# Last batch block: how many embedding fields use the one-hot matmul lookup, and the runs that evacuate them

A Trainium2 kernel in raw Bass, reviewed for correctness before it was run.

## The reference

~~~python
import numpy as np
import jax
import jax.numpy as jnp
def _softmax(x, axis=-1):
    return jax.nn.softmax(x, axis=axis)
def _gelu(x):
    return jax.nn.gelu(x, approximate=True)
def _silu(x):
    return jax.nn.silu(x)
def _sigmoid(x):
    return jax.nn.sigmoid(x)
def _layernorm(x, axis=-1, eps=1e-05):
    m = jnp.mean(x, axis=axis, keepdims=True)
    v = jnp.var(x, axis=axis, keepdims=True)
    return (x - m) / jnp.sqrt(v + eps)
def _scatter_add(tgt, idx, src, axis=0):
    return tgt.at[idx].add(src)
def _segment_sum(src, seg, n):
    return jax.ops.segment_sum(src, seg, n)
kernel_name = 'mk_dlrm_tower_d1_rec_r8_2d8ee4'
def setup_inputs(seed: int=0):
    np.random.seed(seed)
    _w = jnp.asarray
    def _rec_inputs():
        import jax
        import jax.numpy as jnp
        _tk = jax.random.key(seed)
        dense_ctx = jax.random.normal(jax.random.fold_in(_tk, 190), (2048, 16), jnp.float32)
        ids = jnp.stack([jax.random.randint(jax.random.fold_in(_tk, 200 + f), (2048,), 0, v, jnp.int32) for f, v in enumerate([12500, 1250, 1250, 125000, 1000, 1250, 12500, 1000, 12500, 125000, 1000, 12500, 1250, 1000, 125000, 1000])], axis=1)
        tbl_0 = 0.05 * jax.random.normal(jax.random.fold_in(_tk, 500 + 0), (12500, 16), jnp.float32)
        tbl_1 = 0.05 * jax.random.normal(jax.random.fold_in(_tk, 500 + 1), (1250, 16), jnp.float32)
        tbl_2 = 0.05 * jax.random.normal(jax.random.fold_in(_tk, 500 + 2), (1250, 16), jnp.float32)
        tbl_3 = 0.05 * jax.random.normal(jax.random.fold_in(_tk, 500 + 3), (125000, 16), jnp.float32)
        tbl_4 = 0.05 * jax.random.normal(jax.random.fold_in(_tk, 500 + 4), (1000, 16), jnp.float32)
        tbl_5 = 0.05 * jax.random.normal(jax.random.fold_in(_tk, 500 + 5), (1250, 16), jnp.float32)
        tbl_6 = 0.05 * jax.random.normal(jax.random.fold_in(_tk, 500 + 6), (12500, 16), jnp.float32)
        tbl_7 = 0.05 * jax.random.normal(jax.random.fold_in(_tk, 500 + 7), (1000, 16), jnp.float32)
        tbl_8 = 0.05 * jax.random.normal(jax.random.fold_in(_tk, 500 + 8), (12500, 16), jnp.float32)
        tbl_9 = 0.05 * jax.random.normal(jax.random.fold_in(_tk, 500 + 9), (125000, 16), jnp.float32)
        tbl_10 = 0.05 * jax.random.normal(jax.random.fold_in(_tk, 500 + 10), (1000, 16), jnp.float32)
        tbl_11 = 0.05 * jax.random.normal(jax.random.fold_in(_tk, 500 + 11), (12500, 16), jnp.float32)
        tbl_12 = 0.05 * jax.random.normal(jax.random.fold_in(_tk, 500 + 12), (1250, 16), jnp.float32)
        tbl_13 = 0.05 * jax.random.normal(jax.random.fold_in(_tk, 500 + 13), (1000, 16), jnp.float32)
        tbl_14 = 0.05 * jax.random.normal(jax.random.fold_in(_tk, 500 + 14), (125000, 16), jnp.float32)
        tbl_15 = 0.05 * jax.random.normal(jax.random.fold_in(_tk, 500 + 15), (1000, 16), jnp.float32)
        _rk = jax.random.fold_in(_tk, 7)
        r_x0 = -0.000233584 + 0.999828 * jax.random.normal(jax.random.fold_in(_rk, 101), (2048, 39, 16), jnp.float32)
        W_top1 = 0.0606339 * jax.random.normal(jax.random.fold_in(_tk, 801), (272, 512), jnp.float32)
        W_top2 = 0.0441942 * jax.random.normal(jax.random.fold_in(_tk, 802), (512, 256), jnp.float32)
        W_top3 = 0.0625 * jax.random.normal(jax.random.fold_in(_tk, 803), (256, 1), jnp.float32)
        b_top1 = jnp.zeros((512,), jnp.float32)
        b_top2 = jnp.zeros((256,), jnp.float32)
        return (dense_ctx, ids, tbl_0, tbl_1, tbl_2, tbl_3, tbl_4, tbl_5, tbl_6, tbl_7, tbl_8, tbl_9, tbl_10, tbl_11, tbl_12, tbl_13, tbl_14, tbl_15, r_x0, W_top1, b_top1, W_top2, b_top2, W_top3)
    dense_ctx, ids, tbl_0, tbl_1, tbl_2, tbl_3, tbl_4, tbl_5, tbl_6, tbl_7, tbl_8, tbl_9, tbl_10, tbl_11, tbl_12, tbl_13, tbl_14, tbl_15, r_x0, W_top1, b_top1, W_top2, b_top2, W_top3 = _rec_inputs()
    def _L0_rec_setup():
        import jax, jax.numpy as jnp
        import numpy as np
        B, S, F, D, K = (1024, 16, 39, 16, 16)
        key = jax.random.key(seed)
        k1, k2, k3, k4, k5 = jax.random.split(key, 5)
        xl = jax.random.normal(k1, (B, S, D), dtype=jnp.float32)
        x0 = jax.random.normal(k2, (B, F, D), dtype=jnp.float32)
        w = jnp.broadcast_to(jnp.eye(D, dtype=jnp.float32), (K, D, D)) + 0.02 * jax.random.normal(k3, (K, D, D), dtype=jnp.float32)
        alpha = jnp.ones((S * F, K), dtype=jnp.float32) + 0.02 * jax.random.normal(k4, (S * F, K), dtype=jnp.float32)
        hv = jnp.ones((K, D, 1), dtype=jnp.float32) + 0.02 * jax.random.normal(k5, (K, D, 1), dtype=jnp.float32)
        return {'xl': xl, 'x0': x0, 'w': w, 'alpha': alpha, 'hv': hv}
    _L0_rec_all = _L0_rec_setup()
    _L0_rec_in = {k: v for k, v in _L0_rec_all.items() if k in ('w', 'alpha', 'hv')}
    del _L0_rec_all
    return {'dense_ctx': dense_ctx, 'ids': ids, 'tbl_0': tbl_0, 'tbl_1': tbl_1, 'tbl_2': tbl_2, 'tbl_3': tbl_3, 'tbl_4': tbl_4, 'tbl_5': tbl_5, 'tbl_6': tbl_6, 'tbl_7': tbl_7, 'tbl_8': tbl_8, 'tbl_9': tbl_9, 'tbl_10': tbl_10, 'tbl_11': tbl_11, 'tbl_12': tbl_12, 'tbl_13': tbl_13, 'tbl_14': tbl_14, 'tbl_15': tbl_15, 'r_x0': r_x0, 'W_top1': W_top1, 'b_top1': b_top1, 'W_top2': W_top2, 'b_top2': b_top2, 'W_top3': W_top3, 'L0_rec_w': _L0_rec_in['w'], 'L0_rec_alpha': _L0_rec_in['alpha'], 'L0_rec_hv': _L0_rec_in['hv']}
def reference(dense_ctx, ids, tbl_0, tbl_1, tbl_2, tbl_3, tbl_4, tbl_5, tbl_6, tbl_7, tbl_8, tbl_9, tbl_10, tbl_11, tbl_12, tbl_13, tbl_14, tbl_15, r_x0, W_top1, b_top1, W_top2, b_top2, W_top3, L0_rec_w, L0_rec_alpha, L0_rec_hv):
    import jax
    import jax.numpy as jnp
    def _L0_rec_ref(xl, x0, w, alpha, hv):
        import jax, jax.numpy as jnp
        import numpy as np
        B, S, F, D, K = (1024, 16, 39, 16, 16)
        b, s, d = xl.shape
        f = x0.shape[1]
        A = jnp.repeat(x0, s, axis=1)
        Bm = jnp.repeat(xl, f, axis=2).reshape(b, s * f, d)
        out = jnp.einsum('bnh,bnd,nk,khd,kd->bkh', A, Bm, alpha, w, hv[..., 0])
        return out
    e = jnp.stack([tbl_0[ids[:, 0]], tbl_1[ids[:, 1]], tbl_2[ids[:, 2]], tbl_3[ids[:, 3]], tbl_4[ids[:, 4]], tbl_5[ids[:, 5]], tbl_6[ids[:, 6]], tbl_7[ids[:, 7]], tbl_8[ids[:, 8]], tbl_9[ids[:, 9]], tbl_10[ids[:, 10]], tbl_11[ids[:, 11]], tbl_12[ids[:, 12]], tbl_13[ids[:, 13]], tbl_14[ids[:, 14]], tbl_15[ids[:, 15]]], axis=1)
    z = _L0_rec_ref(e, r_x0, L0_rec_w, L0_rec_alpha, L0_rec_hv)
    z = z.reshape(z.shape[0], -1)
    h = jnp.concatenate([z, dense_ctx], axis=1)
    h = jnp.maximum(h @ W_top1 + b_top1, 0.0)
    h = jnp.maximum(h @ W_top2 + b_top2, 0.0)
    y = h @ W_top3
    return y
_drawn_inputs = setup_inputs
def setup_inputs(seed=0):
    import zlib
    import numpy as np
    out = dict(_drawn_inputs(seed))
    spreads = {'b_top1': (0.0, 0.1), 'b_top2': (0.0, 0.1)}
    factors = {}
    for name, (base, spread) in spreads.items():
        noise = np.random.default_rng([zlib.crc32(name.encode()), seed]).standard_normal(out[name].shape)
        drawn = base * np.exp(spread * noise) if base else spread * noise
        out[name] = jnp.asarray(drawn.astype(out[name].dtype))
    for name, factor in factors.items():
        out[name] = (out[name] * factor).astype(out[name].dtype)
    return out
~~~

## The kernel before

This version passed the check below.

Parts that the change does not touch are left out, as marked.

~~~python
from contextlib import ExitStack
import concourse.bass as bass
from concourse import mybir
B, F, S, D, K = 2048, 39, 16, 16, 16
P = 128
HB = 256
NH = B // HB
CH = 2 * HB
NCH = B // CH
UNITS = 2 * ((F + 7) // 8)
BT = CH // P
NT = B // P
FT = (F + 7) // 8
HP = D // 2
QH = HP // 2
CW = 8
ZW = 2 * K
H1, H2 = 512, 256
VOCAB = [12500, 1250, 1250, 125000, 1000, 1250, 12500, 1000, 12500, 125000, 1000, 12500, 1250, 1000, 125000, 1000]
TP = 125
HOT = [4, 1, 2, 5, 12, 7, 10, 13, 15]
N_FIRST = 4
N_LAST = 7
KT = {f: VOCAB[f] // TP for f in HOT}
KT_AT = {f: sum(KT[g] for g in HOT[:n]) for n, f in enumerate(HOT)}
KT_ALL = sum(KT.values())
PACKS = [HOT[:N_FIRST], HOT[N_FIRST:]]
TABLE_LOADS = [[(0, 112), (112, TP)], [(0, TP)]]
PACK_K = [sum(KT[f] for f in pack) for pack in PACKS]
SIZES = [(0, 1, 8), (1, 5, 10), (5, 9, 8)]
assert all(KT[f] == size for lo, hi, size in SIZES for f in HOT[lo:hi])
SIZE_OF = {f: n for n, (lo, hi, _) in enumerate(SIZES) for f in HOT[lo:hi]}
SUMS = [[1, 2, 4, 5], [7, 10, 13, 12, 15]]
SUM_RUNS = [[(0, 2, 2, 3)], [(0, 3, 1, 3), (3, 2, 1, 3)]]
LAST_RUNS = [SUM_RUNS[0], [(0, 2, 1, 3), (3, 1, 1, 1)]]
SUM_W = 5 * D
def end_hot(n):
    return N_LAST if n == NH - 1 else len(HOT)
def hot_with(k, lo, hi):
    having = [j for j in range(lo, hi) if KT[HOT[j]] > k]
    assert having == list(range(having[0], having[-1] + 1))
    return having[0], having[-1] + 1
UH = FT
UNIT_OF = [0, 1, 4, 2, 3]
FILL_OF = [0, 0, 1, 2, 2]
FILL_STEPS = [[0, 1], [2], [3, 4]]
FILL_BLOCKS = [[0, 1], [4], [2, 3]]
X_TILES = 3
STEP_TILE = [0, 0, 1, 2, 2]
LAST_STEP = [1, 2, 4]
TILE_LOADS = [1, 2, 1]
TILE_ROWS = [32, 16, 32]
TILE_AT = [0, 64, 32]
X_ROWS = sum(TILE_ROWS)
NX = 5
NPROD = 4
NPLANE = 9
Y_TILES, QT = 4, 32
GATHERED = [[[f for f in fs if f not in HOT[:end_hot(n)]] for fs in ([0, 1, 2, 3, 4, 5, 6], [13, 14, 15], [7, 8, 9, 10, 11, 12])] for n in range(NH)]
FILL_PACK = [max([p for p, pack in enumerate(PACKS[:2]) for f in pack if f < top]) for top in (7, 16, 16)]
def _windows():
    found = []
    for ft in range(FT):
        fs = range(8 * ft, min(8 * ft + 8, F))
        found.append(next((base, inner) for base in range(S * D) for inner in range(4, 9)
                          if all(0 <= 256 * f // F - (base + 13 * (f % 8 // 2) + inner * (f % 2))
                                 and (256 * f + 255) // F - (base + 13 * (f % 8 // 2) + inner * (f % 2)) < CW
                                 for f in fs)))
    return found
WINDOWS = _windows()
def window_start(f):
    base, inner = WINDOWS[f // 8]
    return base + 13 * (f % 8 // 2) + inner * (f % 2)
EC = max(window_start(f) for f in range(8 * FT)) + CW
assert max(window_start(f) for f in range(16)) + CW <= 7 * D and min(window_start(f) for f in range(32, F)) >= 13 * D
AT_IDENT, AT_H_MASK, AT_K_MASK, AT_ROW = 0, P, 3 * P, 3 * P + K
N_CONSTS = AT_ROW + len(SIZES)
STEPS = UH * NH
BEFORE = -1
PLANES = {}
for _lo, _hi in [(0, N_FIRST), (N_FIRST, len(HOT))]:
    for _k in range(max(KT[f] for f in HOT[_lo:_hi])):
        PLANES.setdefault(BEFORE, []).append((0, *hot_with(_k, _lo, _hi), _k))
PLANES[0] = [PLANES[BEFORE].pop()]
KEEPS = {}
for _n in range(1, NH):
    _steps = range(1, 3) if _n == 1 else range(4, 7) if _n == 2 else range(7, 11) if _n == 3 else range(UH * (_n - 1) - 4, UH * (_n - 1) + 1)
    _most = max(KT.values())
    for _k in range(_most):
        PLANES.setdefault(_steps[_k * len(_steps) // _most], []).append((_n, *hot_with(_k, 0, end_hot(_n)), _k))
    KEEPS[_steps[-1] + (1 if _n == 1 else 2)] = _n
ALL_PLANES = [plane for s in sorted(PLANES) for plane in PLANES[s]]
PLANE_AT = {(n, lo, k): at for at, (n, lo, hi, k) in enumerate(ALL_PLANES)}
PLANES_BY = {n: max(at for at, plane in enumerate(ALL_PLANES) if plane[0] == n) + 1 for n in range(NH)}
FIRST_PLANES = sum(n == 0 and lo < N_FIRST for n, lo, hi, k in ALL_PLANES)
def kept_at(n, p):
    return p + 1 if n == 0 else n + 2
PE_IDS = 4
JOBS = {BEFORE: [("ids", n, j) for n in range(2) for j in range(0, len(HOT), 2)]}
for _n in range(2, PE_IDS):
    for _j in range(0, len(HOT), 2):
        JOBS.setdefault(2 * _n - 3 + _j // 5, []).append(("ids", _n, _j))
FIRST_JOBS = N_FIRST // 2
IDS_JOBS = (len(HOT) + 1) // 2
for _n in range(NH):
    for _t, _job in [(0, ("l1", _n, 0)), (1, ("l1", _n, 1)), (2, ("l2", _n, 0)), (4, ("l2", _n, 1)), (5, ("l3", _n, 0))]:
        JOBS.setdefault(min(UH * (_n + 1) + _t, STEPS), []).append(_job)
for _s in range(UH, STEPS + 1):
    JOBS.get(_s, []).sort(key=lambda job: job[1])
ALL_JOBS = [job for s in sorted(JOBS) for job in JOBS[s]]
JOB_AT = {job: n for n, job in enumerate(ALL_JOBS)}
def last_ids(n):
    return max(JOB_AT[job] for job in JOB_AT if job[:2] == ("ids", n))
IDLE_TURNS = {(0, 1): 4, (0, 2): 10, (1, 0): 10}
CONTRACTS = {2: [0, 1], 3: [2], 4: [3], 5: [4]}
for _n in range(1, NH):
    CONTRACTS[UH * _n + 3] = [UH * _n, UH * _n + 1, UH * _n + 2]
    CONTRACTS[UH * _n + 5] = [UH * _n + 3, UH * _n + 4]
GATHERS_AFTER = [-1, 1, 2]
IDS_REL = {UH * (n - 1) - 7: n for n in range(PE_IDS, NH)}
def x0_loads(tile):
    return sum(TILE_LOADS[was % X_TILES] for was in range(tile % NX, tile + 1, NX))
CB = 8
CW1, CX = H1 // CB, B // CB
def program(nc, t):
    fp32, bf16, fp16, i32 = mybir.dt.float32, mybir.dt.bfloat16, mybir.dt.float16, mybir.dt.int32
    ALU, ACT = mybir.AluOpType, mybir.ActivationFunctionType
    AX = mybir.AxisListType
    ctx = ExitStack()
    with ctx:
        def sb(name, shape, dt):
            return ctx.enter_context(nc.sbuf_tensor(name, shape, dt))
        def sem(name):
            return ctx.enter_context(nc.semaphore(name))
        banks = [ctx.enter_context(nc.psum_tensor(f"bank{n}", [P, 512], fp32)) for n in range(8)]
        win_bank, o_bank, z_bank, t_bank = banks[0:3], banks[3:5], banks[5], banks[6:8]
        consts = sb("consts", [P, N_CONSTS], fp32)
        ident = consts[:, AT_IDENT:AT_IDENT + P]
        h8_mask = consts[:, AT_H_MASK:AT_H_MASK + 2]
        h4_mask = sb("h4_mask", [P, 2], fp32)
        k_mask = consts[:, AT_K_MASK:AT_K_MASK + K]
        alpha = sb("alpha", [P, FT, K], fp32)
        row_of = sb("row_of", [P, len(SIZES)], fp32)
        id8 = sb("id8", [len(HOT), len(HOT)], fp32)
        alpha_r = sb("alpha_r", [P, 2, FT, K], fp32)
        alpha_p = sb("alpha_p", [P, FT, 3, 3 * K], bf16)
        w_hv = sb("w_hv", [P, 2, D + 1], fp32)
        v_dk = sb("v_dk", [P, 2, D], fp32)
        v_diag = sb("v_diag", [P, 2, 2 * P], fp32)
        m_w = sb("m_w", [P, UH, 2 * P], fp32)
        table = sb("table", [TP, KT_ALL, D], fp32)
        parts = sb("parts", [TP, KT_ALL, 3, D], bf16)
        ids_all = sb("ids_all", [P, NT, S], i32)
        ids_half = sb("ids_half", [len(HOT), B], fp16)
        pick = sb("pick", [len(HOT), len(HOT)], fp16)
        ids_b = sb("ids_b", [P, 2, len(HOT), HB], fp16)
        onehot = sb("onehot", [TP, NPLANE, len(HOT), HB], bf16)
        e = sb("e", [P, NT, EC], fp32)
        e_cols = sb("e_cols", [P, 2, 2, UH * P], fp32)
        x0 = sb("x0", [P, NX, HP * HB], fp32)
        warm = sb("warm", [P, 2], fp32)
        prod = sb("prod", [P, NPROD, HP * HB], fp32)
        spare = prod[:].rearrange("p a c -> p (a c)")
        n_win = FT * D // 2 * P // 2
        at_win = 2 * HP * HB
        windows_c = spare[:, at_win:at_win + n_win].bitcast(bf16).rearrange("p (g d c) -> p g d c", g=FT, d=D // 2)
        assert at_win + n_win <= NPROD * HP * HB
        first_rest = [prod[0:TP, 1, n * PACK_K[0] * D:(n + 1) * PACK_K[0] * D].rearrange("p (k d) -> p k d", d=D) for n in range(2)]
        zeros = sb("zeros", [P, 512], bf16)
        neg_ident = sb("neg_ident", [TP, TP], bf16)
        tower = sb("tower", [P, 10 * HB], fp32)
        h1 = tower[:, 0:4 * HB].rearrange("p (a c) -> p a c", a=H1 // P)
        h2 = tower[:, 4 * HB:6 * HB].rearrange("p (a c) -> p a c", a=H2 // P)
        z_t = tower[:, 6 * HB:10 * HB].rearrange("p (n a c) -> p n a c", n=2, a=2)
        ids_hot = tower[0:len(HOT), 0:B].bitcast(i32)
        ab_t = tower[:, 0:2 * FT * P].rearrange("p (s m) -> p s m", s=2)
        ctx_x = sb("ctx_x", [32 + D, B], fp32)
        ctx_w = sb("ctx_w", [32 + D, H1], fp32)
        w1_z = sb("w1_z", [P, 2, H1], fp32)
        w2 = sb("w2", [P, H1 // P, H2], fp32)
        b_w3 = sb("b_w3", [P, (H1 + 2 * H2) // P], fp32)
        b1, b2, w3 = b_w3[:, 0:H1 // P], b_w3[:, H1 // P:(H1 + H2) // P], b_w3[:, (H1 + H2) // P:]
        w3_col = sb("w3_col", [P, H2 // P, QT], fp32)
        y_rows = sb("y_rows", [P, 2, HB // Y_TILES], fp32)
        in_ids = sem("in_ids")
        in_ids_0 = sem("in_ids_0")
        in_ids_hot = sem("in_ids_hot")
        in_row = sem("in_row")
        in_id8 = sem("in_id8")
        ids_stored = sem("ids_stored")
        in_ids_b = {n: sem(f"in_ids_b_{n}") for n in range(PE_IDS, NH)}
        ids_rel = sem("ids_rel")
        w3_cleared = sem("w3_cleared")
        w3_set = sem("w3_set")
        pick_made = sem("pick_made")
        in_h4 = sem("in_h4")
        in_consts = sem("in_consts")
        in_w_hv = sem("in_w_hv")
        in_alpha = sem("in_alpha")
        in_win = [sem(f"in_win_{n}") for n in range(2)]
        in_table = [sem(f"in_table_{p}") for p in range(2)]
        in_tower = sem("in_tower")
        in_b_w3 = sem("in_b_w3")
        in_ctx = sem("in_ctx")
        in_x0 = [sem(f"in_x0_{slot}") for slot in range(NX)]
        gathered = [[sem(f"gathered_{n}_{j}") for j in range(3)] for n in range(NH)]
        y_stored = [sem(f"y_stored_{n}") for n in range(2)]
        warm_set = sem("warm_set")
        ids_cast = sem("ids_cast")
        padded = sem("padded")
        v_made = sem("v_made")
        v_spread = sem("v_spread")
        alpha_split = sem("alpha_split")
        alpha_rest = sem("alpha_rest")
        table_split = sem("table_split")
        neg_made = sem("neg_made")
        table_rest = sem("table_rest")
        first_left = sem("first_left")
        zeros_set = sem("zeros_set")
        ab_summed = sem("ab_summed")
        alpha_cleared = sem("alpha_cleared")
        ab_t_kept = sem("ab_t_kept")
        m_summed = sem("m_summed")
        m_kept = sem("m_kept")
        hot_made = sem("hot_made")
        hot_used = sem("hot_used")
        rows_kept = sem("rows_kept")
        e_spread = sem("e_spread")
        win_turned = sem("win_turned")
        prod_made = sem("prod_made")
        z_summed = sem("z_summed")
        z_kept = sem("z_kept")
        t_filled = sem("t_filled")
        t_emptied = sem("t_emptied")
        N_TOWER_LOADS, N_CTX_LOADS = 2, 4
        block = ctx.enter_context(nc.Block())
        ab_bank = [win_bank[1], win_bank[1], win_bank[2], win_bank[2], win_bank[2]]
        M_SUMS = [([4], win_bank[1]), ([0, 1], z_bank), ([2, 3], win_bank[2])]
        ab_at, in_bank = [0, P, 0, P, 2 * P], [2, 2, 5, 5, 5]
        _first_k = KT[HOT[N_FIRST]]
        TABLES_LEFT = [(slice(KT_AT[HOT[N_FIRST]], KT_AT[HOT[N_FIRST]] + _first_k), o_bank[1][0:TP, 0:_first_k * D].rearrange("p (k d) -> p k d", d=D)),
# ... lines 242 to 323 left out
        def _(dve):
# ... lines 325 to 336 left out
            def keep_rows(n, packs):
                dve.wait_ge(hot_used, FIRST_PLANES if (n, packs) == (0, [0]) else PLANES_BY[n])
                for p in packs:
                    for first, places, fields, apart in (SUM_RUNS if n < NH - 1 else LAST_RUNS)[p]:
                        src = bass.AP(o_bank[p], first * D, [[512, P], [3 * SUM_W, 2], [fields * D, places], [1, fields * D], [SUM_W, 3]])
                        dst = bass.AP(e, 2 * n * EC + SUMS[p][first] * D, [[NT * EC, P], [EC, 2], [apart * D, places], [1, fields * D]])
# ... lines 343 to 760 left out
def kernel(**inputs):
# ... lines 762 to 783 left out
    t = {name.removesuffix("_dram"): nc.dram_tensor(name, value.shape, mybir.dt.from_np(value.dtype), kind="ExternalInput").ap()
         for name, value in arrays.items()}
    t["ids_half"] = nc.dram_tensor("ids_half_dram", (S, B), mybir.dt.float16).ap()
    t["w1_ctx_parts"] = nc.dram_tensor("w1_ctx_parts_dram", (3, D, CB, CW1 + CX), mybir.dt.bfloat16).ap()
    out = nc.dram_tensor("out_dram", (B, 1), mybir.dt.float32, kind="ExternalOutput").ap()
# ... lines 789 to 792 left out
~~~

## The change

The last block of 256 rows used the one-hot matmul lookup for only seven of the nine small tables and fetched fields 13 and 15 with indirect gathers. This version sets `N_LAST = 9`, so the last block looks up all nine small tables on TensorE, as every earlier block does. `LAST_RUNS` becomes `SUM_RUNS`, so the PSUM sums of fields 13 and 15 are also reduced into `e`. The last block then needs fewer gathers near the end of the program.

~~~diff
--- before.py
+++ after.py
@@ -19,9 +19,9 @@
 VOCAB = [12500, 1250, 1250, 125000, 1000, 1250, 12500, 1000, 12500, 125000, 1000, 12500, 1250, 1000, 125000, 1000]
 TP = 125
 HOT = [4, 1, 2, 5, 12, 7, 10, 13, 15]
 N_FIRST = 4
-N_LAST = 7
+N_LAST = 9
 KT = {f: VOCAB[f] // TP for f in HOT}
 KT_AT = {f: sum(KT[g] for g in HOT[:n]) for n, f in enumerate(HOT)}
 KT_ALL = sum(KT.values())
 PACKS = [HOT[:N_FIRST], HOT[N_FIRST:]]
@@ -31,9 +31,9 @@
 assert all(KT[f] == size for lo, hi, size in SIZES for f in HOT[lo:hi])
 SIZE_OF = {f: n for n, (lo, hi, _) in enumerate(SIZES) for f in HOT[lo:hi]}
 SUMS = [[1, 2, 4, 5], [7, 10, 13, 12, 15]]
 SUM_RUNS = [[(0, 2, 2, 3)], [(0, 3, 1, 3), (3, 2, 1, 3)]]
-LAST_RUNS = [SUM_RUNS[0], [(0, 2, 1, 3), (3, 1, 1, 1)]]
+LAST_RUNS = SUM_RUNS
 SUM_W = 5 * D
 def end_hot(n):
     return N_LAST if n == NH - 1 else len(HOT)
 def hot_with(k, lo, hi):
~~~

## The check

The check is the build for the chip, then a run in the instruction-level simulator with its race detector on. The run must end, and the outputs must be finite and agree with the reference within bounds. The ways it can end:

A. it passes
B. a data race: two accesses to the same memory (SBUF, PSUM or DRAM) that nothing orders, a PSUM bank conflict among them
C. a semaphore race: a wait that different increments can meet, or an increment or clear that is not ordered with a wait and can change what the wait sees
D. deadlock or hang: instructions wait on each other for ever, whether the build finds the cycle, the simulator stops, or the run times out
E. NaN or inf turns up in an output or on the way
F. wrong values: finite, but they differ from the reference by more than the check allows
G. a read of memory that was never written or still holds another tile's data, or an access out of bounds
H. the build refuses the kernel: no space, an operand or instruction that the hardware rules do not allow, or a check of the builder such as low-precision accumulation
I. the chip stops the program with an error

## The review, before the run

The edit changes `end_hot(7)` from 7 to 9 and the runs that `keep_rows(7, ...)` walks. Everything derived from them was recomputed for the last block.

**Who writes fields 13 and 15 of `e` for n = 7.** `HOT[:9]` holds all of [4, 1, 2, 5, 12, 7, 10, 13, 15]. `GATHERED[7]` therefore goes from [[0,3,6],[13,14,15],[8,9,11]] to [[0,3,6],[14],[8,9,11]], and no group is empty. Fields 13 and 15 are now written by `keep_rows`. With `LAST_RUNS = SUM_RUNS`, pack 1 runs (0,3,1,3), giving 7, 10, 13, and (3,2,1,3), giving 12, 15. These match `SUMS[1] = [7, 10, 13, 12, 15]`, so each field has exactly one writer. Changing only one of the two constants would have left columns unwritten or written twice. Both changed.

**Access patterns in `keep_rows`.** Source starts are 0 and 3*16 = 48, with a place step of 16. The last column read is 240 + 2*80 + 79 = 479, below 512. Destinations start at fields 7 and 12 and step 48 columns, ending inside field 15. Pack 1 still takes two runs, so the number of DVE instructions per pack is unchanged. Any `rows_kept` count tied to packs or runs stays the same.

**Planes.** For n = 7, k = 0..7 gives `hot_with` = (0, 9) instead of (0, 7). For k = 8, 9 it gives (1, 5) in both versions. The contiguity assert holds because the sizes are 8,10,10,10,10,8,8,8,8. The block still has ten planes, at steps 26 to 30. `PLANE_AT`, `PLANES_BY`, `FIRST_PLANES` and the slot rotation over `NPLANE = 9` keep their numbers. A plane nine fields wide fits `onehot`, shaped `[TP, NPLANE, len(HOT), HB]`, as earlier blocks show.

**Order of PSUM reads.** `keep_rows` waits `dve.wait_ge(hot_used, ... PLANES_BY[n])`. The plane count is unchanged, so this threshold is unchanged and still covers the last plane of block 7. The new matmuls belong to those planes. This relies on `hot_used` counting planes, which `PLANES_BY` implies.

**Readers of the new columns.** `FILL_PACK` is [0, 1, 1] in both versions, so the second and third fills already depend on pack 1. `kept_at(7, p)` is 9, and `KEEPS[32] = 7` precedes the block's units, which start at step 35. Blocks 4 to 6 have the same relative schedule. `e` has its own rows for each block, so nothing there is reused.

**Ids for the extra fields.** `ids_b` has nine rows per slot. Block 7 is released at step 23, while block 5, the previous user of that slot, finishes its planes at step 20. `IDS_REL` does not depend on `N_LAST`. The "ids" jobs cover n < 4 and are untouched.

**Gather semaphores.** `gathered[7][1]` now gets one field's gathers instead of three. Blocks 0 to 6 already have this group size. The wait is safe if it is derived from the length of `GATHERED[n][j]`. A literal count for the last block would hang, but per-block lists make that unlikely.

**PSUM written bits.** Fields 13 and 15 now accumulate in the same columns of `o_bank[1]` as in earlier blocks. No new bank or zero region is involved.

**Numerics and space.** Fields 13 and 15 go through the three-part bf16 split already used for seven blocks. No buffer changes size.

The place that deserves the least trust is code not shown: the gather loop and its waits, the `ids_b` load for n = 7, and the PE loop over a plane's fields. A special case there for `NH - 1` that hard-codes 7, or the presence of a leftover field, would break. The visible code uses `end_hot` throughout and keys `LAST_RUNS` separately, which suggests the parameter was meant to be moved. With 9 the last block takes the path of blocks 4 to 6, which passed.

Chances: A 0.93, B 0.015, C 0.005, D 0.015, E 0.005, F 0.01, G 0.01, H 0.01, I 0.0.

Forecast: A

## The result

The version passed the check. It also gave the right result on a Trainium2 chip.

## An earlier try

An earlier version of this change read memory that it had not written, or went out of bounds:

~~~text
RuntimeError: Attempt to read data for sbuf tensor e (id: 24) accessed memory that's partially uninitialized
~~~

From that version to this one:

~~~diff
--- before.py
+++ after.py
@@ -26,19 +26,19 @@
 KT_ALL = sum(KT.values())
 PACKS = [HOT[:N_FIRST], HOT[N_FIRST:]]
 TABLE_LOADS = [[(0, 112), (112, TP)], [(0, TP)]]
 PACK_K = [sum(KT[f] for f in pack) for pack in PACKS]
 SIZES = [(0, 1, 8), (1, 5, 10), (5, 9, 8)]
 assert all(KT[f] == size for lo, hi, size in SIZES for f in HOT[lo:hi])
 SIZE_OF = {f: n for n, (lo, hi, _) in enumerate(SIZES) for f in HOT[lo:hi]}
 SUMS = [[1, 2, 4, 5], [7, 10, 13, 12, 15]]
 SUM_RUNS = [[(0, 2, 2, 3)], [(0, 3, 1, 3), (3, 2, 1, 3)]]
-LAST_RUNS = [SUM_RUNS[0], [(0, 2, 1, 3), (3, 1, 1, 1)]]
+LAST_RUNS = SUM_RUNS
 SUM_W = 5 * D
 def end_hot(n):
     return N_LAST if n == NH - 1 else len(HOT)
 def hot_with(k, lo, hi):
     having = [j for j in range(lo, hi) if KT[HOT[j]] > k]
     assert having == list(range(having[0], having[-1] + 1))
     return having[0], having[-1] + 1
 UH = FT
 UNIT_OF = [0, 1, 4, 2, 3]
~~~

## Which parts matter

Each of these was run through the same check:

- the change without its part at lines 23 to 23 (from `N_LAST = 7`) of the kernel before: failed with a data race ("RaceCondition: Single-core race (core 0) / WRITE(e) without proper synchronization with prior op WRITE(e) that updates gathered_7_1 to 16, but this WRITE only waited on gathered_7_1 >= 0. The prior op is SDMA packets on SWDGE queue 0 (qPoolDynamic) engines 0,1,2,3,4,5,6,7,8,9,10,11,12,13,14,15 (#104 on engine 0). / Prior Instruction I-496 :  PL DMACopy out=[dt.float32@e_set+3890:[[4208, 128], [1, 16]]] in=[dt.float32@tbl_13_dram_set:[[16, 1000], [1, 16]], dt.int32@ids_all_set+237:[[256, 128], [1, 1]], R[Pool_last_index_494]] queue=qPoolDynamic mode=Copy ")
- the change without its part at lines 35 to 35 (from `LAST_RUNS = [SUM_RUNS[0], [(0, 2, 1, 3), (3, 1, 1, 1)]]`) of the kernel before: read memory that it had not written, or went out of bounds ("RuntimeError: Attempt to read data for sbuf tensor e (id: 24) accessed memory that's partially uninitialized")

## Why

The change moves fields 13 and 15 of the last block (n = 7) from indirect gathers to the one-hot matmul lookup. Two constants decide who writes those columns of `e`, and they must name the same fields.

**Fetching side.** `N_LAST` feeds `end_hot`, and `end_hot` feeds `GATHERED` through `f not in HOT[:end_hot(n)]`. `HOT[:7]` stops before 13 and 15, so the old last block gathered [13, 14, 15] in its second group. `HOT[:9]` leaves only [14]. The same function bounds the planes through `hot_with(k, 0, end_hot(_n))`: k = 0..7 now gives (0, 9), and k = 8, 9 still gives (1, 5).

**Evacuating side.** `LAST_RUNS` tells `keep_rows` which PSUM sums to reduce into `e`. A run is (first, places, fields, apart). The old pack 1 runs `[(0, 2, 1, 3), (3, 1, 1, 1)]` wrote fields 7, 10 and 12. `SUM_RUNS[1]`, `[(0, 3, 1, 3), (3, 2, 1, 3)]`, writes 7, 10, 13 and then 12, 15. With the gathers [0, 3, 6], [14], [8, 9, 11] and pack 0's 4, 1, 2, 5, each of the sixteen fields has one writer.

Both halves were tested alone, and each failed in its own way.

- **Only `LAST_RUNS` changed.** Fields 13 and 15 are still gathered, and `keep_rows` writes them too. The tool reports two writes of `e`, the later having "only waited on gathered_7_1 >= 0". The named prior op is the gather at offset 3890. The partition step 4208 is `NT*EC`, so `EC` is 263, and 3890 = 14*263 + 13*16. That is field 13 in row 14 of `e`, the first half of block 7. `keep_rows` waits on `hot_used`, which says nothing about a gather. The message does not name the later writer's engine; that it is `keep_rows` is inferred from the destinations `keep_rows` writes in the printed code.
- **Only `N_LAST` changed.** No gather fetches 13 and 15, and no run copies their sums out, so the columns stay unwritten: "accessed memory that's partially uninitialized". The earlier try had the same `N_LAST = 9` with the old `LAST_RUNS` and gave the same error.

**Ordering for the new writes.** `dve.wait_ge(hot_used, ... PLANES_BY[n])` covers them provided `hot_used` counts finished planes, which the printed lines imply but do not show. Block 7 still has ten planes, at steps 26 to 30, so the threshold does not move. The extra sums belong to those planes. `KEEPS[32] = 7` puts the evacuation before the block's units, which begin at step 35.

**Ranges.** The largest source column is 240 + 160 + 79 = 479 of 512. The destinations end with field 15, at column 256 of 263. A nine-field plane fits `onehot`, which is sized by `len(HOT)`.

**Not settled.** The gather loop and its waits, the `ids_b` load and the TensorE loop over a plane are left out above. The pass shows that they follow the shorter group and the wider planes; it does not show by which lines. What the version with only `LAST_RUNS` changed would have read from the PSUM columns of fields 13 and 15 is not shown. Whether dropping the gathers saves time is not shown.

## On a chip

The result states that this version was also right on a Trainium2 chip, so for this version correctness on the chip is not left open. Nothing shown gives a time on the chip, so whether the last block runs faster is open.

## The review in hindsight

The forecast was right. The deciding step was to list the fields that each side covers: `GATHERED[7]` becomes [[0,3,6],[14],[8,9,11]], while `SUM_RUNS[1]` yields 7, 10, 13, 12, 15, so "each field has exactly one writer".

The review then said "Changing only one of the two constants would have left columns unwritten or written twice". The two runs with a part left out show exactly that: the data race for the columns written twice, the uninitialised read for those left unwritten.

Its other numbers also check out against the printed code: ten planes at steps 26 to 30, `FILL_PACK` of [0, 1, 1], column 479 as the last read, and `KEEPS[32] = 7`. It placed its remaining doubt in the gather loop, the `ids_b` load and the TensorE loop, which were not printed, and said so. The pass closed that doubt; no line shown could have.

## What to carry to other kernels

When a change moves columns of a buffer from one producer to another, list for every producer the exact columns it writes and check that each column is covered once. Two constants that encode the same split must move together: here one alone gave a write-write race with a DMA, and the other alone gave a read of unwritten memory. Then check that the wait in front of the new writer counts the work that now produces the data, and that its threshold is right for the new amount of that work.
